# A change to a kernel

A Trainium2 kernel in raw Bass. Each change is traced through the code before it is run; then its result is given, and at the end why.

## The inputs

From the reference program:

~~~python
kernel_name = 'mk_perceiver_d2_seqx_r8_99e5c0'
~~~

The reference program's inputs, by name, type and shape:

~~~text
x: float32 [16, 64, 128]
ctx_1024: float32 [16, 1601, 128]
mask_Bx1x1xS2_ff0: float32 [16, 1, 1, 1601]
L0_xattn_Wq: float32 [128, 128]
L0_xattn_bq: float32 [128]
L0_xattn_Wk: float32 [128, 128]
L0_xattn_bk: float32 [128]
L0_xattn_Wv: float32 [128, 128]
L0_xattn_bv: float32 [128]
L0_attn_W_Q: float32 [128, 128]
L0_attn_W_K: float32 [128, 128]
L0_attn_W_V: float32 [128, 128]
L0_attn_W_o: float32 [128, 128]
L0_ffn_gate: float32 [128, 8]
L0_ffn_experts_w1: float32 [8, 128, 512]
L0_ffn_experts_w2: float32 [8, 512, 128]
L0_ffn_experts_w3: float32 [8, 128, 512]
L1_xattn_cq_w: float32 [128, 128]
L1_xattn_cq_b: float32 [128]
L1_xattn_ck_w: float32 [128, 128]
L1_xattn_ck_b: float32 [128]
L1_xattn_cv_w: float32 [128, 128]
L1_xattn_cv_b: float32 [128]
L1_xattn_co_w: float32 [128, 128]
L1_xattn_co_b: float32 [128]
L1_xattn_co_g: float32 [128]
L1_xattn_co_be: float32 [128]
L1_xattn_sq_w: float32 [128, 128]
L1_xattn_sq_b: float32 [128]
L1_xattn_sk_w: float32 [128, 128]
L1_xattn_sk_b: float32 [128]
L1_xattn_sv_w: float32 [128, 128]
L1_xattn_sv_b: float32 [128]
L1_xattn_so_w: float32 [128, 128]
L1_xattn_so_b: float32 [128]
L1_xattn_so_g: float32 [128]
L1_xattn_so_be: float32 [128]
L1_xattn_fi_w: float32 [128, 512]
L1_xattn_fi_b: float32 [512]
L1_xattn_fo_w: float32 [512, 128]
L1_xattn_fo_b: float32 [128]
L1_xattn_fo_g: float32 [128]
L1_xattn_fo_be: float32 [128]
L1_attn_key: float32 [256, 2, 128]
L1_attn_value: float32 [256, 2, 128]
L1_attn_in_w: float32 [384, 128]
L1_attn_in_b: float32 [384]
L1_attn_out_w: float32 [128, 128]
L1_attn_out_b: float32 [128]
L1_ffn_W_router: float32 [128, 8]
L1_ffn_b_router: float32 [8]
L1_ffn_W1: float32 [8, 128, 512]
L1_ffn_b1: float32 [8, 512]
L1_ffn_W2: float32 [8, 512, 128]
L1_ffn_b2: float32 [8, 128]
~~~

## The kernel

This version passes the check below. Parts that the changes do not touch are left out, as marked.

~~~python
from contextlib import ExitStack
import concourse.bass as bass
from concourse import mybir
F32 = mybir.dt.float32
F32R = mybir.dt.float32r
U32 = mybir.dt.uint32
ALU = mybir.AluOpType
ACT = mybir.ActivationFunctionType
AX = mybir.AxisListType.X
ABSMAX = bass.bass_isa.ReduceOp.max
BATCH, SEQ, DIM = 16, 64, 128
TOKENS = BATCH * SEQ
PAIRS = TOKENS // 128
HEADS, HD = 16, 8
KEYS = 1601
FULL = KEYS // 128
TAIL = KEYS - FULL * 128
KT = FULL + 1
KPAD = KEYS + 1
CHUNKS = [(0, 512), (512, 512), (1024, 512), (1536, KPAD - 1536)]
ROUNDS = PAIRS // 2
EXPERTS, FF = 8, 512
FC = FF // 128
EPS = 1e-5
QMAX = 127.0
ROUND = 12582912.0
NEG = -1e30
# ... lines 28 to 30 left out
    def __init__(self, sem, steps):
        self.sem, self.at, self.n = sem, {s: k + 1 for k, s in enumerate(steps)}, len(steps)
        assert len(self.at) == self.n
        self.steps, self.next = list(steps), 0
    def done(self, ins, step):
        assert self.steps[self.next] == step, (step, self.steps[self.next])
        self.next = (self.next + 1) % self.n
        ins.then_inc(self.sem, 1)
    def value(self, step, i=0):
        return i * self.n + self.at[step]
def build(nc, A, out, scratch, mask_parts):
    ctx = ExitStack()
    with ctx:
        def sb(name, shape, dt=F32):
            return ctx.enter_context(nc.sbuf_tensor(name, shape, dt))
        def sem(name):
            return ctx.enter_context(nc.semaphore(name))
        PS = ctx.enter_context(nc.psum_tensor("PS", [128, 8 * 512], F32))
        def bank(k, n=512, parts=128):
            return PS[0:parts, 512 * k:512 * k + n]
        consts = sb("consts", [128, C_END])
        ident = consts[:, C_ID:C_ID + 128]
# ... lines 53 to 57 left out
        W = {}
# ... lines 59 to 66 left out
        W["L1_ffn_W_router"] = sb("w_router", [128, EXPERTS])
        W["L1_ffn_b2"] = sb("w_b2", [EXPERTS, 128])
        co_w = sb("co_w", [128, 2, 128])
        COLS = {}
# ... lines 71 to 74 left out
        ROWS = {}
# ... lines 76 to 81 left out
        xT_all = sb("xT_all", [128, TOKENS])
        tok_w = sb("tok_w", [128, PAIRS, EXPERTS])
# ... lines 84 to 105 left out
        KS = [sb("KS0", [128, 4, KPAD], F32R)[:, :, :],
              sb("KS1", [128, 4, KPAD], F32R)[:, :, :]]
        qh, ql = kh[:, 0:TOKENS], kl[:, 0:TOKENS]
        QS = sb("QS", [128, 4, TOKENS], F32R)
        QB = [sb(f"QB{b}", [128, 1024], F32R) for b in range(2)]
        VA = [value_area.rearrange("p (k h c) -> p k h c", k=KT, h=HEADS // 2),
              early[:, :].rearrange("p (k h c) -> p k h c", k=KT, h=HEADS // 2)]
        PT = sb("PT", [128, 2, 1024])
# ... lines 114 to 125 left out
        w1 = expert_area[:, 0:2 * FF].rearrange("p (j f) -> p j f", j=2)
# ... lines 127 to 148 left out
        LANE = [dict(kbd=tail_area[:, 0:2048], pr=tail_area[:, 2048:3072], prT=prT[:, :],
# ... lines 150 to 154 left out
        X = ctxT[:, :, :].rearrange("p b k -> p (b k)")[:, 0:3 * TOKENS].rearrange("p (s t) -> p s t", s=3)
# ... lines 156 to 166 left out
        w_tT = prT[0:EXPERTS, :]
        P = {}
        def progress(name, steps):
            P[name] = Progress(sem(name), steps)
        def at(eng, name, step, i=0):
            eng.wait_ge(P[name].sem, P[name].value(step, i))
# ... lines 173 to 178 left out
        state = {"links": 0, "base": 0}
        def link(ins):
            ins.then_inc(dve_link, 1)
            state["links"] += 1
            nc.vector.wait_ge(dve_link, state["base"] + state["links"])
        def vdone(ins, name, step, i=0):
            P[name].done(ins, step)
            at(nc.vector, name, step, i)
        def in_loop(i, per_round, body):
            base, start = state["base"], state["links"]
            state["base"], state["links"] = base + start + i * per_round, 0
            body()
            assert state["links"] == per_round, (state["links"], per_round)
            state["base"], state["links"] = base, start
        def apart():
            nc.vector.memset(blank[:, :], 0.0)
        def apart_g(n, k):
            if not isinstance(n, int):
                nc.gpsimd.tensor_tensor(blank_g[:, k:k + 1], consts[:, 0:1], consts[:, 0:1], ALU.mult)
        V, T, S, G = nc.vector, nc.tensor, nc.scalar, nc.gpsimd
        def mm(o, l, r, start=True, stop=True, **k):
            return T.matmul(o, l, r, start=start, stop=stop, **k)
        def ln_all_vector(r, src, dst):
# ... lines 202 to 206 left out
            V.wait_ge(ln_stats, 2 * PAIRS * (r + 1))
            V.tensor_scalar(var_all[:, :].unsqueeze(2), mv_all[:, :, 1:2], EPS, None, ALU.add).then_inc(ln_var, 1)
            V.wait_ge(ln_rstd, r + 1)
            for t in range(PAIRS):
# ... lines 211 to 213 left out
        def ln_all_gpsimd(r):
            G.wait_ge(ln_var, r + 1)
            G.tensor_tensor(rstd_all[:, :], var_all[:, :], minus_half.broadcast_to([128, PAIRS]), ALU.pow).then_inc(ln_rstd, 1)
        def transpose_vector(r):
            for h in range(2):
                V.wait_ge(ln_T, 2 * r + h + 1)
                V.tensor_copy(xT_all[:, 512 * h:512 * h + 512], bank(6 + h)).then_inc(ln_xT, 1)
        def transpose_tensor(r, src):
            for h in range(2):
                for t in range(4):
                    last = T.transpose(PS[:, 512 * (6 + h) + 128 * t:512 * (6 + h) + 128 * t + 128], src[:, 4 * h + t, :], ident)
                last.then_inc(ln_T, 1)
# ... lines 226 to 238 left out
        def transpose_heads():
            for h in range(2):
                for t in range(4):
                    last = T.transpose(PS[:, 512 * (6 + h) + 128 * t:512 * (6 + h) + 128 * t + 128], t_all[:, 4 * h + t, :], ident)
                last.then_inc(heads_T, 1)
# ... lines 244 to 250 left out
            def scores(i, lane):
                L, n = LANE[lane], str(lane)
                at(T, st + "_k" + n, "kbd", i)
                at(T, st + "_g" + n, "kbd", i)
                for g in range(2):
                    for c in range(2):
                        last = mm(PS[SEQ * g:SEQ * g + SEQ, 512 * (L["bank"] + c):512 * (L["bank"] + c) + 512],
                                  L["q"][:, SEQ * g:SEQ * g + SEQ], L["kbd"][:, 1024 * g + 512 * c:1024 * g + 512 * c + 512])
                P[st + "_s" + n].done(last, "s")
            def two_tiles(i):
                for lane in range(2):
                    L, n = LANE[lane], str(lane)
                    at(T, st + "_a" + n, "exp", i)
                    for b in range(8):
                        last = T.transpose(PS[:, 512 * (L["bank"] + 2) + 128 * b:512 * (L["bank"] + 2) + 128 * b + 128],
                                           L["pr"][:, 128 * b:128 * b + 128], ident)
                    P[st + "_p" + n].done(last, "pT")
                    if not (isinstance(i, int) and i == ROUNDS - 1):
                        scores(i + 1, lane)
                    at(T, st + "_a" + n, "pT", i)
                    for g in range(2):
                        for b in range(8):
                            last = mm(PS[SEQ * g:SEQ * g + SEQ, 512 * (L["bank"] + 2) + 18 * b:512 * (L["bank"] + 2) + 18 * b + 18],
                                      L["prT"][:, 128 * b + SEQ * g:128 * b + SEQ * g + SEQ],
                                      L["values"][:, 144 * g + 18 * b:144 * g + 18 * b + 18])
                    P[st + "_o" + n].done(last, "o")
# ... lines 277 to 282 left out
        def heads_done(eng, st):
            if st == "a1":
                at(eng, st + "_v", "o")
            else:
                for lane in "01":
                    at(eng, st + "_v" + lane, "o", ROUNDS - 1)
        def attn_scalar(st, scale=1.0):
            with S.Fori(0, PAIRS // 2) as i:
                for lane in range(2):
                    at(S, st + f"_v{lane}", "sub", i)
                    P[st + f"_a{lane}"].done(S.activation(LANE[lane]["pr"], LANE[lane]["pr"], ACT.Exp, scale=scale), "exp")
                    P[st + f"_a{lane}"].done(
                        S.activation(LANE[lane]["values"].rearrange("p (b c) -> p b c", c=18)[:, :, 0:16],
                                     V_all[:, bass.ds(512 * i + 256 * lane, 256)].rearrange("p (b c) -> p b c", c=16),
                                     ACT.Copy), "values")
                    at(S, st + f"_p{lane}", "pT", i)
                    b = 512 * (LANE[lane]["bank"] + 2)
                    P[st + f"_a{lane}"].done(S.activation(LANE[lane]["prT"], PS[:, b:b + 1024], ACT.Copy), "pT")
        def spread_keys(eng, dst, tile, g):
            hm = head_mask.unsqueeze(2).broadcast_to([128, HEADS, SEQ])
            src = K_all[:, bass.ds(128 * tile + SEQ * g, SEQ)].unsqueeze(1).broadcast_to([128, HEADS, SEQ])
            return eng.tensor_tensor(dst[:, 1024 * g:1024 * g + 1024].rearrange("p (h k) -> p h k", h=HEADS), src, hm, ALU.mult)
        def attn_gpsimd(st):
            with G.Fori(0, PAIRS // 2) as i:
                for lane in range(2):
                    at(G, st + f"_k{lane}", "q", i)
                    apart_g(i, lane)
                    P[st + f"_g{lane}"].done(spread_keys(G, LANE[lane]["kbd"], 2 * i + lane, 1), "kbd")
# ... lines 311 to 332 left out
                P[st + "_v"].done(V.tensor_tensor(t_all, t_all, v_bias, ALU.add), "o")
# ... lines 334 to 337 left out
        def heads_vector(st, mask, unit=None):
# ... lines 339 to 341 left out
            def keys(i, lane):
                L = LANE[lane]
                vdone(V.tensor_copy(L["q"], Q_all[:, bass.ds(256 * i + 128 * lane, 128)]), st + f"_k{lane}", "q", i)
                P[st + f"_k{lane}"].done(spread_keys(V, L["kbd"], 2 * i + lane, 0), "kbd")
            def subtract_max(i, lane):
                L = LANE[lane]
                at(V, st + f"_s{lane}", "s", i)
                sc = PS[:, 512 * L["bank"]:512 * L["bank"] + 1024].rearrange("p (h k) -> p h k", h=HEADS)
                p3 = L["pr"].rearrange("p (h k) -> p h k", h=HEADS)
                if mask is not None:
                    link(V.tensor_tensor(p3, sc, mask.unsqueeze(1).broadcast_to([128, HEADS, SEQ]), ALU.add))
                    sc = p3
                link(V.reduce_max(L["smax"], sc, AX))
                P[st + f"_v{lane}"].done(V.tensor_tensor(p3, sc, L["smax"].unsqueeze(2).broadcast_to([128, HEADS, SEQ]),
                                                         ALU.subtract), "sub")
            def normalise(i, lane):
                L = LANE[lane]
                at(V, st + f"_o{lane}", "o", i)
                blocks = PS[:, 512 * (L["bank"] + 2):512 * (L["bank"] + 2) + 144].rearrange("p (b c) -> p b c", c=18)
                s2 = L["ssum"].rearrange("p (b h) -> p b h", h=2)
                link(V.reciprocal(s2, blocks[:, :, 16:18]))
                if unit is not None:
                    link(V.tensor_scalar(L["ssum"], L["ssum"], unit, None, ALU.mult))
                P[st + f"_v{lane}"].done(
                    V.tensor_tensor(t_all[:, bass.ds(2 * i + lane, 1), :].rearrange("p t (b h d) -> p (t b) h d", b=8, h=2),
                                    blocks[:, :, 0:16].rearrange("p b (h d) -> p b h d", h=2),
                                    s2.unsqueeze(3).broadcast_to([128, 8, 2, HD]), ALU.mult), "o")
            def two_tiles(i):
                for lane in range(2):
                    subtract_max(i, lane)
                    if not (isinstance(i, int) and i == ROUNDS - 1):
                        keys(i + 1, lane)
                    if lane == 1:
                        normalise(i, 0)
                    elif not (isinstance(i, int) and i == 0):
                        normalise(i - 1, 1)
            for lane in range(2):
                keys(0, lane)
            at(V, st + "_p", "V")
            vdone(V.tensor_tensor(V_all.rearrange("p (g c) -> p g c", g=2 * PAIRS),
                                  PS[:, 2048:4096].rearrange("p (g c) -> p g c", g=2 * PAIRS),
                                  consts[:, C_VM2:C_VM2 + 128].unsqueeze(1).broadcast_to([128, 2 * PAIRS, 128]), ALU.mult),
                  st + "_v", "V")
            two_tiles(0)
            with V.Fori(0, ROUNDS - 2) as i:
                in_loop(i, PER[st], lambda: two_tiles(i + 1))
            state["links"] += (ROUNDS - 2) * PER[st]
            two_tiles(ROUNDS - 1)
            normalise(ROUNDS - 1, 1)
        def route_tensor(st, r, gate, b2=None):
            for t in range(PAIRS):
                if t % 4 == 0:
                    T.wait_ge(ln_xT, 2 * r + t // 4 + 1)
                last = mm(PS[:, EXPERTS * t:EXPERTS * (t + 1)], xT_all[:, 128 * t:128 * t + 128], gate)
            P[st + "_p"].done(last, "log")
            if b2 is None:
                return
            at(T, st + "_v", "w")
            for t in range(PAIRS):
                last = T.transpose(PS[0:EXPERTS, 1024 + 128 * t:1152 + 128 * t], tok_w[:, t, :], ident)
            P[st + "_p"].done(last, "wT")
            at(T, st + "_v", "wT")
            for t in range(PAIRS):
                last = mm(PS[:, 2048 + 128 * t:2176 + 128 * t], w_tT[:, 128 * t:128 * t + 128], b2)
            P[st + "_p"].done(last, "b2")
        def route_scalar(st):
            at(S, st + "_v", "gap")
            P[st + "_a"].done(S.activation(gates[:, 2, :, :], gates[:, 1, :, :], ACT.Exp), "gate")
        def route_vector(st, bias=None):
            at(V, st + "_p", "log")
            logits = PS[:, 0:EXPERTS * PAIRS].rearrange("p (t e) -> p t e", t=PAIRS)
            if bias is None:
                link(V.tensor_copy(lg[:, :, :], logits))
            else:
                link(V.tensor_tensor(lg[:, :, :], logits, bias.unsqueeze(1).broadcast_to([128, PAIRS, EXPERTS]), ALU.add))
            found = 2 * PAIRS * int(st[1])
            for t in range(PAIRS):
                V.max(top8[:, t, :], lg[:, t, :]).then_inc(top_found, 1)
            V.wait_ge(top_found, found + PAIRS)
            for t in range(PAIRS):
                V.max_index(topi[:, t, :], top8[:, t, :], lg[:, t, :]).then_inc(top_found, 1)
            V.wait_ge(top_found, found + 2 * PAIRS)
            link(V.tensor_copy(gates[:, 0, :, :], topi[:, :, 0:2]))
            vdone(V.tensor_tensor(gates[:, 1, :, :], top8[:, :, 0:2], top8[:, :, 0:1].broadcast_to([128, PAIRS, 2]), ALU.subtract),
                  st + "_v", "gap")
            at(V, st + "_a", "gate")
            link(V.reduce_sum(den[:, :], gates[:, 2, :, :], AX))
            link(V.reciprocal(den[:, :], den[:, :]))
            link(V.tensor_tensor(gates[:, 3, :, :], gates[:, 2, :, :], den[:, :].unsqueeze(2).broadcast_to([128, PAIRS, 2]), ALU.mult))
            every = [128, PAIRS, EXPERTS]
            for k, dst in enumerate((hot[:, :, :], tok_w[:, :, :])):
                link(V.tensor_tensor(dst, iota8.unsqueeze(1).broadcast_to(every), gates[:, 0, :, k:k + 1].broadcast_to(every), ALU.is_equal))
                link(V.tensor_tensor(dst, dst, gates[:, 3, :, k:k + 1].broadcast_to(every), ALU.mult))
            vdone(V.tensor_tensor(tok_w[:, :, :], tok_w[:, :, :], hot[:, :, :], ALU.add), st + "_v", "w")
        CH = range(FC)
        JT = [(j, t) for j in range(2) for t in range(2)]
        EXPERT_STEPS = []
# ... lines 439 to 441 left out
        def step_name(kind, n, c):
            return "%s%d%d" % (kind, *JT[n]) + ("" if c is None else str(c))
        def moe_progress(name, gated):
            progress(name + "_p", [step_name(*step) for step in EXPERT_STEPS])
            progress(name + "_a", [step_name(*step) for step in EXPERT_STEPS if step[0] == "h"])
            progress(name + "_v", ["w0", "w1"] + [step_name(*step) for step in EXPERT_STEPS if gated or step[0] == "y"])
            progress(name + "_x", ["hi", "lo"])
            progress(name + "_g", [f"{w}{part}{j}" for j in range(2) for w in (("w1", "w3") if gated else ("w1",))
                                   for part in ("hi", "lo")])
            P[name + "_w"] = [sem(name + f"_weights{j}") for j in range(2)]
        def moe_gpsimd(name, gated, i):
            for j in range(2):
                G.wait_ge(P[name + "_w"][j], 48 * i + 48)
                for k, w in enumerate((w1, w3) if gated else (w1,)):
                    hi, lo = split_w[j][k]
                    P[name + "_g"].done(G.tensor_tensor(hi, w[:, j, :], one.broadcast_to([128, FF]), ALU.mult), f"w{2 * k + 1}hi{j}")
                    at(G, name + "_g", f"w{2 * k + 1}hi{j}", i)
                    P[name + "_g"].done(G.tensor_tensor(lo, w[:, j, :], hi, ALU.subtract), f"w{2 * k + 1}lo{j}")
        def split_tokens(name, r):
            V.wait_ge(ln_xT, 2 * r + 2)
            vdone(V.tensor_copy(split_x[0], xT_all[:, :]), name + "_x", "hi")
            P[name + "_x"].done(V.tensor_tensor(split_x[1], xT_all[:, :], split_x[0], ALU.subtract), "lo")
        def moe_load(name, srcs, e, j):
            W1, W3, W2, B1 = srcs
            ld = P[name + "_w"][j]
            def dma(dst, src):
                nc.sync.dma_start(dst, src).then_inc(ld, 16)
            dma(w1[:, j, :], W1[bass.ds(e, 1), :, :].rearrange("e h f -> (e h) f"))
            dma(w2[:, j, :, :], W2[bass.ds(e, 1), :, :].rearrange("e (c p) n -> p (e c) n", p=128))
            if W3 is not None:
                dma(w3[:, j, :], W3[bass.ds(e, 1), :, :].rearrange("e h f -> (e h) f"))
            else:
                dma(b1[:, j, :], B1[bass.ds(e, 1), :].rearrange("e (c p) -> p (e c)", p=128))
        def moe_sync(sp, name, srcs):
            for j in range(2):
                moe_load(name, srcs, j, j)
            with sp.Fori(0, EXPERTS // 2 - 1) as i:
                for j in range(2):
                    at(sp, name + "_p", f"y{j}1", i)
                    moe_load(name, srcs, 2 * i + 2 + j, j)
        def moe_tensor(name, gated, i):
            used = name + ("_v" if gated else "_a")
            for kind, n, c in EXPERT_STEPS:
                j, t = JT[n]
                if kind == "h":
                    if c >= 2:
                        at(T, used, step_name("h", n, c - 2), i)
                    elif n:
                        at(T, used, step_name("h", n - 1, c + 2), i)
                    elif c == 0:
                        at(T, name + "_v", "w1", i)
                    if t == 0 and c == 0:
                        at(T, name + "_g", f"w{3 if gated else 1}lo{j}", i)
                    toks = slice(512 * t, 512 * t + 512)
                    for k in range(2 if gated else 1):
                        o = bank(2 * (c % 2) + k)
                        hi, lo = (part[:, 128 * c:128 * c + 128] for part in split_w[j][k])
                        mm(o, hi, split_x[0][:, toks], stop=False)
                        mm(o, hi, split_x[1][:, toks], start=False, stop=False)
                        last = mm(o, lo, split_x[0][:, toks], start=False)
                    P[name + "_p"].done(last, step_name("h", n, c))
                    continue
                at(T, used, step_name("h", n, 3), i)
                if n >= 2:
                    at(T, name + "_v", step_name("y", n - 2, None), i)
                for q in range(4):
                    for c in CH:
                        last = mm(PS[:, 512 * (4 + t) + q * 128:512 * (4 + t) + (q + 1) * 128],
                                  hidT[n % 2][:, c, q * 128:(q + 1) * 128], w2[:, j, c, :], start=c == 0, stop=c == FC - 1)
                P[name + "_p"].done(last, step_name("y", n, None))
        def moe_scalar(name, gated, i):
            for kind, n, c in EXPERT_STEPS:
                if kind == "y":
                    continue
                at(S, name + "_p", step_name("h", n, c), i)
                if gated:
                    ins = S.activation(g_act[:, c % 2, :], bank(2 * (c % 2)), ACT.Silu)
                else:
                    j = JT[n][0]
                    ins = S.activation(hidT[n % 2][:, c, :], bank(2 * (c % 2)), ACT.Relu, bias=b1[:, j, c:c + 1])
                P[name + "_a"].done(ins, step_name("h", n, c))
        def moe_vector(name, gated, i):
            for j in range(2):
                vdone(V.tensor_copy(wcol[:, j, :].unsqueeze(2), tok_w[:, :, bass.ds(2 * i + j, 1)]), name + "_v", f"w{j}", i)
            for kind, n, c in EXPERT_STEPS:
                j, t = JT[n]
                if kind == "h":
                    if gated:
                        at(V, name + "_a", step_name("h", n, c), i)
                        P[name + "_v"].done(V.tensor_tensor(hidT[n % 2][:, c, :], g_act[:, c % 2, :],
                                                            bank(2 * (c % 2) + 1), ALU.mult), step_name("h", n, c))
                    continue
                at(V, name + "_p", step_name("y", n, None), i)
                for q in range(4):
                    last = V.scalar_tensor_tensor(x[:, 4 * t + q, :],
                                                  PS[:, 512 * (4 + t) + q * 128:512 * (4 + t) + (q + 1) * 128],
                                                  wcol[:, j, 4 * t + q:4 * t + q + 1], x[:, 4 * t + q, :],
                                                  ALU.mult, ALU.add)
                    if q < 3:
                        link(last)
                vdone(last, name + "_v", step_name("y", n, None), i)
        QUANT = ["wi", "wo", "X", "Q", "O", "Y"]
        TG = [(0, 4), (4, 4), (8, 4), (12, 1)]
        progress("pre_p", ["WqT", "WvT"])
        progress("pre_v", ["WqT", "WvT"])
        CT = [(b, g) for b in range(2) for g in range(4)]
# ... lines 548 to 555 left out
        for st in ("a0", "a1", "a2"):
# ... lines 557 to 566 left out
        for st in ("r0", "r1"):
# ... lines 568 to 577 left out
        CS = range(len(CHUNKS))
        MAXIMA = [(p, c) for p in range(8) for c in CS]
# ... lines 580 to 627 left out
        WLOADS = []
# ... lines 629 to 640 left out
        FIRST = [w for w in WLOADS if w[0] in (W["L0_xattn_Wq"], W["L0_xattn_Wk"], W["L0_xattn_Wv"],
                                               COLS["L0_xattn_bq"], COLS["L0_xattn_bk"], ROWS["L0_xattn_bv"])]
        WLOADS = [w for w in WLOADS if w not in FIRST]
        N_W = len(WLOADS) + 16
        def pairs(eng, pair):
            with eng.Fori(0, 3) as i:
                pair(2 * i, 0)
                pair(2 * i + 1, 1)
            pair(6, 0)
            pair(7, 1)
        def slots(eng, slot):
            for n in (-2, -1, 0, 1):
                slot(n, n % 2)
            with eng.Fori(0, 5) as i:
                slot(2 * i + 2, 0)
                slot(2 * i + 3, 1)
            for n in (12, 13, 14, 15, 16):
                slot(n, n % 2)
        BESIDE = {k: ([], None) for k in range(KT)}
# ... lines 660 to 664 left out
        def present(item, n):
            c = isinstance(n, int)
            if item == "sum":
                return not (c and n < 1)
            if item[0] == "k":
                return not (c and n > 13)
            return not (c and (n < -1 or n > 14))
        def maxima(n, k, part=None):
            m = [item for item in BESIDE[k][0] if present(item, n)]
            return m if part is None else (m[:2], m[2:])[part]
        def side(n, k):
            item = BESIDE[k][1]
            return [item] if item and present(item, n) else []
# ... lines 678 to 697 left out
        def load_pair(n, q):
            for b in range(2):
                row = ctx_in[bass.ds(2 * n + b, 1), :, :].rearrange("b k d -> (b k) d")
                nc.sync.dma_start(ctx_nat[q][:, b, 0:FULL, :], row[0:FULL * 128, :].rearrange("(p t) d -> p t d", t=FULL)
                                  ).then_inc(ctx_loaded[q], 16)
                nc.sync.dma_start(ctx_nat[q][0:TAIL, b, FULL, :], row[FULL * 128:KEYS, :]).then_inc(ctx_loaded[q], 16)
        def load_context(n, q):
            nc.sync.dma_start(ctxT[:, q, 0:KEYS], scratch[bass.ds(n, 1), :, :].rearrange("b p k -> (b p) k")
                              ).then_inc(ctxT_loaded[q], 16)
# ... lines 707 to 749 left out
            def save(n):
                for b in range(2):
                    at(sp, "ct_a", f"ct{b}3", n)
                    sp.dma_start(scratch[bass.ds(2 * n + b, 1), :, :].rearrange("b p k -> (b p) k"), ctxT[:, b, 0:KEYS]
                                 ).then_inc(ctxT_saved[b], 16)
            def save_and_load(n, q):
                save(n + 1)
                at(sp, "ca_p", "pc", n)
                load_pair(n + 2, q)
# ... lines 759 to 812 left out
            def all_max(k, step, stage):
                at(G, stage, step)
                P["q_all"].done(G.partition_all_reduce(gmax[:, k:k + 1], amax[:, k:k + 1], 128, ABSMAX),
                                QUANT[k])
# ... lines 817 to 868 left out
        def _(act):
            act.wait_ge(first_loads, 16 * len(FIRST))
            act.wait_ge(consts_loaded, 16)
            def copy_context(b, g, n):
                if g == 0 and not (isinstance(n, int) and n < 1):
                    act.wait_ge(ctxT_saved[b], 16 * n)
                    at(S, "ca_p", "s", n - 1)
                at(S, "ct_p", f"ct{b}{g}", n)
                w = 512 if g < 3 else TAIL
                P["ct_a"].done(S.activation(ctxT[:, b, 512 * g:512 * g + w], bank(4 + g % 2, w), ACT.Copy), f"ct{b}{g}")
            def pair(n, q):
                for m, (b, g) in enumerate(CT):
                    if m == 3:
                        at(S, "ca_v", "max", n)
                        P["ca_a"].done(S.activation(P0, PS[:, 0:KEYS], ACT.Exp, bias=l0s[:, 3:4],
                                                    scale=float(DIM) ** -0.5, accum_out=l0s[:, 4:5]), "exp")
                    if not (isinstance(n, int) and n > 6):
                        copy_context(b, g, n + 1)
            for b, g in CT:
                copy_context(b, g, 0)
            pairs(act, pair)
            for stack in KS:
                S.activation(stack.rearrange("p g k -> p (g k)"), consts[:, C_KROW:C_KROW + 1].broadcast_to([128, 4 * KPAD]),
                             ACT.Copy).then_inc(stacks_ready, 1)
            act.wait_ge(loads, 16 * N_W)
            attn_scalar("a0")
            route_scalar("r0")
            with act.Fori(0, EXPERTS // 2) as i:
                moe_scalar("e0", True, i)
            act.wait_ge(P["e0_v"].sem, EXPERTS // 2 * P["e0_v"].n)
            S.activation(QS[:, :, :].rearrange("p g t -> p (g t)"), consts[:, C_QROW:C_QROW + 1].broadcast_to([128, 4 * TOKENS]),
                         ACT.Copy).then_inc(stacks_ready, 1)
            act.wait_ge(qs_stacked, 16 * 12)
            act.wait_ge(consts_ready, 3)
            def empty(item, n, q):
                if item[0] == "v":
                    g = int(item[1])
                    k0, k = TG[g]
# ... lines 907 to 910 left out
                if item[0] == "k":
# ... lines 912 to 915 left out
                    if c == 0 and not (isinstance(n, int) and n < -1):
                        for g in range(4):
                            act.wait_ge(ks_stacked[g], 48 * (n + 2))
                    P["keys_a"].done(S.activation(kh[:, c0:c0 + cw], bank(7, cw), ACT.Identity,
                                                  bias=COLS["L1_xattn_ck_b"][:, 0:1]), f"kh{c}")
            def slot(n, q):
                c = isinstance(n, int)
                for k in range(KT):
# ... lines 924 to 938 left out
                    for item in side(n, k):
                        empty(item, n, q)
            slots(act, slot)
            attn_scalar("a1")
            for c in range(FC):
                for h in range(2):
                    at(S, "ff_p", f"f{c}{h}")
                    P["ff_a"].done(S.activation(hid[:, c, 512 * h:512 * h + 512], bank(2 * (c % 2) + h), ACT.Gelu,
                                                bias=COLS["L1_xattn_fi_b"][:, c:c + 1]), f"f{c}{h}")
            attn_scalar("a2", unit[:, 0:1])
            route_scalar("r1")
            with act.Fori(0, EXPERTS // 2) as i:
                moe_scalar("e1", False, i)
        @block.tensor
        def _(pe):
            pe.wait_ge(first_loads, 16 * len(FIRST))
            pe.wait_ge(consts_loaded, 16)
            P["pre_p"].done(T.transpose(bank(6, 128), W["L0_xattn_Wq"][:, :], ident), "WqT")
            P["pre_p"].done(T.transpose(bank(7, 128), W["L0_xattn_Wv"][:, :], ident), "WvT")
            at(T, "pre_v", "WvT")
            pe.wait_ge(ln_xn, PAIRS)
            transpose_tensor(0, u_all)
            for h in range(2):
                pe.wait_ge(ln_xT, h + 1)
                P["q0_p"].done(mm(bank(h), WqT[:, :], xT_all[:, 512 * h:512 * h + 512]), f"q{h}")
            for h in range(2):
                at(T, "q0_v", f"q{h}")
# ... lines 966 to 970 left out
            def transpose_context(b, g, n, q):
                m = 4 * b + g
                if m == 0:
                    pe.wait_ge(ctx_loaded[q], 32 * (n - q) + 64)
                if m >= 2:
                    at(T, "ct_a", "ct%d%d" % CT[m - 2], n)
# ... lines 977 to 984 left out
            def probabilities(g, n):
                if g == 0:
                    at(T, "ca_a", "exp", n)
                if g >= 2:
                    at(T, "ca_v", f"p{g - 2}", n)
                k0, k = TG[g]
                rows = 128 if g < 3 else TAIL
                for j in range(k):
                    o = 512 * (6 + g % 2) + 128 * j
                    last = T.transpose(PS[0:rows, o:o + 128], P0[:, (k0 + j) * 128:(k0 + j) * 128 + rows], ident)
                P["ca_p"].done(last, f"p{g}")
            def pair(n, q):
# ... lines 997 to 1021 left out
                at(T, "ca_v", "pc", n)
                P["ca_p"].done(mm(PS[:, 1792:1920], pcT[:, :], WvT[:, :]), "y")
            at(T, "q0_v", "qk")
            for b, g in CT:
                transpose_context(b, g, 0, 0)
            pairs(pe, pair)
            pe.wait_ge(loads, 16 * N_W)
            pe.wait_ge(ln_xn, 2 * PAIRS)
            transpose_tensor(1, u_all)
            attn_tensor("a0", 1, *(W["L0_attn_W_" + n][:, :] for n in "QKVo"))
            pe.wait_ge(ln_xn, 3 * PAIRS)
            transpose_tensor(2, u_all)
            route_tensor("r0", 2, W["L0_ffn_gate"][:, :])
            at(T, "r0_v", "w")
            at(T, "e0_x", "lo")
            with pe.Fori(0, EXPERTS // 2) as i:
                moe_tensor("e0", True, i)
            pe.wait_ge(P["e0_v"].sem, 4 * P["e0_v"].n)
            pe.wait_ge(consts_ready, 3)
            pe.wait_ge(ln_xn, 4 * PAIRS)
            transpose_tensor(3, u_all)
            for h in range(2):
                pe.wait_ge(ln_xT, 6 + h + 1)
                P["q3_p"].done(mm(bank(h), W["L1_xattn_cq_w"][:, :], xT_all[:, 512 * h:512 * h + 512]), f"q{h}")
            def beside(item, n, q):
                if item[0] != "m":
                    bank7_free(item, n)
                if item == "sum":
                    at(T, "acc_a", "acc", n - 1)
                    P["sum_p"].done(mm(bank(7, 256), consts[:, C_SEL:C_SEL + 128], acc_sb), "sum")
                elif item[0] == "v":
                    g = int(item[1])
# ... lines 1054 to 1059 left out
                elif item[0] == "k":
                    c0, cw = CHUNKS[int(item[1])]
                    cw = min(cw, KEYS - c0)
                    if item == "k0":
                        pe.wait_ge(ctxT_loaded[q], 8 * (n + 2 - q) + 16)
                    P["keys_p"].done(mm(bank(7, cw), W["L1_xattn_ck_w"][:, :], ctxT[:, q, c0:c0 + cw]), item)
                elif item == "nm":
                    at(T, "max_v", "nm", n + 1)
                    P["max_p"].done(T.transpose(bank(7, 128, 8), nm[:, :], ident), "nm")
                else:
                    p, c = int(item[1]), int(item[2])
                    m = 4 * p + c
                    if m == 0:
                        at(T, "qb_g", "qb", n + 1)
                        pe.wait_ge(mask_stacked, 16 * (n + 2))
                    if c == 0 and p % 2 == 0:
                        pe.wait_ge(ks_stacked[p // 2], 48 * (n + 2))
                    if m >= 2:
                        at(T, "max_v", "m%d%d" % MAXIMA[m - 2], n + 1)
# ... lines 1079 to 1096 left out
            def slot(n, q):
                c = isinstance(n, int)
                for k in range(KT):
                    if not (c and (n < 0 or n > 15)):
                        rows = 128 if k < FULL else TAIL
                        par = (k + q) % 2
                        if k == 0:
                            pe.wait_ge(nm_stacked, 32 * (n + 1))
                        if k >= 2:
                            at(T, "exp_a", f"e{k - 2}", n)
# ... lines 1107 to 1131 left out
            for c in range(FC):
                for h in range(2):
                    pe.wait_ge(ln_xT, 10 + h + 1)
                    if c >= 2:
                        at(T, "ff_a", f"f{c - 2}{h}")
# ... lines 1137 to 1148 left out
            P["qw_p"].done(T.transpose(bank(3, 128), W["L1_attn_out_w"][:, :], ident), "woT")
            pe.wait_ge(ln_xn, 8 * PAIRS)
            transpose_tensor(6, u_all)
            pe.wait_ge(ln_xT, 14)
            for s_ in range(3):
                for h in range(2):
                    P["qx_p"].done(mm(bank(2 * s_ + h), WiT[:, s_, :], xT_all[:, 512 * h:512 * h + 512]), f"X{s_}{h}")
            at(T, "qo_v", "V")
            heads_tensor("a2", X[:, 2, :], ident)
            at(T, "qo_v", "Oint")
            transpose_heads()
            pe.wait_ge(heads_copied, 6)
            for t in range(PAIRS):
                last = mm(PS[:, 128 * t:128 * t + 128], K_all[:, 128 * t:128 * t + 128], WoT)
            P["qo_p"].done(last, "y")
            pe.wait_ge(ln_xn, 9 * PAIRS)
            transpose_tensor(7, u_all)
            route_tensor("r1", 7, W["L1_ffn_W_router"][:, :], W["L1_ffn_b2"][:, :])
            at(T, "r1_v", "end")
            at(T, "e1_x", "lo")
            with pe.Fori(0, EXPERTS // 2) as i:
                moe_tensor("e1", False, i)
        @block.vector
        def _(dve):
            dve.wait_ge(first_loads, 16 * len(FIRST))
            dve.wait_ge(consts_loaded, 16)
            dve.wait_ge(x_loaded, 16)
            at(V, "pre_p", "WqT")
            vdone(V.tensor_copy(WqT[:, :], bank(6, 128)), "pre_v", "WqT")
            at(V, "pre_p", "WvT")
            vdone(V.tensor_copy(WvT[:, :], bank(7, 128)), "pre_v", "WvT")
            flat = "p t d -> p (t d)"
            def rows_of(name):
                return ROWS[name][:, :].unsqueeze(1).broadcast_to([128, PAIRS, 128])
            x_now = x[:, :, :]
            ln_all_vector(0, x, u_all)
# ... lines 1185 to 1193 left out
            def copy_queries(n, q):
                P["qk_v"].done(V.tensor_copy(l0qk[:, q, :], l0qk_all[:, bass.ds(128 * n, 128)]), "qk")
# ... lines 1196 to 1217 left out
            def quant_scale(k):
                at(V, "q_all", QUANT[k])
                link(V.tensor_scalar(qscale[:, k:k + 1], gmax[:, k:k + 1], 1.0 / QMAX, 1e-8, ALU.mult, ALU.max))
                link(V.reciprocal(qinv[:, k:k + 1], qscale[:, k:k + 1]))
            def quantise(t, k):
                link(V.tensor_scalar(t, t, qinv[:, k:k + 1], ROUND, ALU.mult, ALU.add))
                link(V.tensor_scalar(t, t, ROUND, QMAX, ALU.subtract, ALU.min))
                return V.tensor_scalar(t, t, -QMAX - 1.0, None, ALU.max)
            def largest(k, src):
                return V.reduce_max(amax[:, k:k + 1], src, AX, apply_absolute_value=True)
            def weights_largest():
                dve.wait_ge(loads, 16 * N_W)
                vdone(largest(0, wi), "qw_v", "wi")
                vdone(largest(1, wo), "qw_v", "wo")
            def weights_quantised():
                quant_scale(0)
                link(quantise(wi, 0))
                quant_scale(1)
                vdone(quantise(wo, 1), "qw_v", "quantised")
# ... lines 1237 to 1240 left out
                def two_pairs():
                    pair(2 * i, 0)
                    pair(2 * i + 1, 1)
# ... lines 1244 to 1248 left out
            transpose_vector(1)
            dve.wait_ge(mask_split, 3)
            dve.wait_ge(loads, 16 * N_W)
            for b in range(2):
                dve.wait_ge(ctxT_saved[b], 16 * PAIRS)
            attn_vector("a0", None, None, None, causal)
            y8 = PS[:, 0:1024].rearrange("p (t d) -> p t d", t=PAIRS)
            link(V.tensor_tensor(x_now, x_now, y8, ALU.add))
            ln_all_vector(2, x, u_all)
            transpose_vector(2)
            split_tokens("e0", 2)
            route_vector("r0")
            with dve.Fori(0, EXPERTS // 2) as i:
                in_loop(i, PER["e0"], lambda: moe_vector("e0", True, i))
            state["links"] += EXPERTS // 2 * PER["e0"]
            def add_bias(b):
                link(V.tensor_tensor(u_all[:, :, :], u_all[:, :, :], rows_of(b), ALU.add))
            def post_norm(y, g, be, r):
                link(V.tensor_tensor(t_all, y, u_all[:, :, :], ALU.add))
                ln_all_vector(r, t_all, t_all)
                link(V.tensor_tensor(t_all, t_all, rows_of(g), ALU.mult))
                return V.tensor_tensor(u_all[:, :, :], t_all, rows_of(be), ALU.add)
            def beside(item, n, q):
                if item == "sum":
                    at(V, "sum_p", "sum", n - 1)
                    if not (isinstance(n, int) and n < 2):
                        at(V, "fin_g", "on", n - 2)
                    P["sum_v"].done(V.reciprocal(rsum, bank(7, 256)), "sum")
# ... lines 1277 to 1293 left out
            def slot(n, q):
                for k in range(KT):
                    passed = side(n, k - 1) if k else []
                    for item in passed + maxima(n, k) if k == 2 else maxima(n, k, 0) + passed + maxima(n, k, 1):
                        beside(item, n, q)
            ln_all_vector(3, x, u_all)
            transpose_vector(3)
            for h in range(2):
                at(V, "q3_p", f"q{h}")
                vdone(V.tensor_scalar(PT[:, 0, 512 * h:512 * h + 512], bank(h), COLS["L1_xattn_cq_b"][:, 0:1], HD ** -0.5,
                                      ALU.add, ALU.mult), "q3_v", f"qf{h}")
            dve.wait_ge(mask_saved, 32)
            vdone(V.tensor_copy(qh, PT[:, 0, :]), "q3_v", "qh")
            vdone(V.tensor_tensor(ql, PT[:, 0, :], qh, ALU.subtract), "q3_v", "ql")
            dve.wait_ge(qs_stacked, 16 * 12)
            add_bias("L1_xattn_co_b")
            slots(dve, slot)
# ... lines 1311 to 1321 left out
            link(post_norm(y8, "L1_xattn_fo_g", "L1_xattn_fo_be", 6))
            V.tensor_tensor(x_now, x_now, u_all[:, :, :], ALU.add).then_inc(x_updated, 1)
            dve.wait_ge(x_updated, 1)
            at(V, "qw_p", "woT")
            for c in range(3):
# ... lines 1327 to 1355 left out
            for h in range(2):
                dve.wait_ge(heads_T, 4 + h + 1)
                V.tensor_copy(K_all.rearrange("p (l s) -> p s l", l=BATCH)[:, 32 * h:32 * h + 32, :],
                              bank(6 + h).rearrange("p (s l) -> p s l", l=BATCH)).then_inc(heads_copied, 1)
            at(V, "qo_p", "y")
            link(V.scalar_tensor_tensor(Y_all, PS[:, 0:1024].rearrange("p (t d) -> p t d", t=PAIRS), unit[:, 1:2],
                                        rows_of("L1_attn_out_b"), ALU.mult, ALU.add))
            Yf = Y_all.rearrange("p t d -> p (t d)")
            vdone(largest(5, Yf), "qx_v", "Y")
            quant_scale(5)
            link(quantise(Yf, 5))
            xf = x[:, :, :].rearrange("p t d -> p (t d)")
            vdone(V.scalar_tensor_tensor(xf, Yf, qscale[:, 5:6], xf, ALU.mult, ALU.add), "qx_v", "x")
            ln_all_vector(8, x, u_all)
            transpose_vector(7)
            split_tokens("e1", 7)
            route_vector("r1", router_b[:, :])
            at(V, "r1_p", "wT")
            vdone(V.tensor_copy(w_tT, PS[0:EXPERTS, 1024:2048]), "r1_v", "wT")
            at(V, "r1_p", "b2")
            vdone(V.tensor_tensor(x_now, x_now, PS[:, 2048:3072].rearrange("p (t d) -> p t d", t=PAIRS), ALU.add), "r1_v", "end")
            with dve.Fori(0, EXPERTS // 2) as i:
                in_loop(i, PER["e1"], lambda: moe_vector("e1", False, i))
SCHEDULE = ((1, "sum", 0), (2, "v0", 3), (3, "v1", 4), (4, "v2", 4), (5, "v3", 4), (6, "k0", 4),
            (7, "k1", 4), (8, "k2", 4), (9, "k3", 5), (10, "nm", 0))
PER = {"ca": 8, "a0": 6, "e0": 12, "a1": 4, "a2": 8, "e1": 12}
def constants():
    import numpy as np
    c = np.zeros((128, C_END), np.float32)
    p = np.arange(128)
    c[:, C_ID:C_ID + 128] = np.eye(128)
    c[:, C_HM:C_HM + 16] = p[:, None] // HD == np.arange(16)[None]
# ... lines 1388 to 1401 left out
NAMES = [
# ... lines 1403 to 1411 left out
def kernel(**inputs):
# ... lines 1413 to 1418 left out
    aps = {name: nc.dram_tensor("in_" + name, a.shape, F32, kind="ExternalInput").ap() for name, a in arrays.items()}
    out = nc.dram_tensor("out_0", (BATCH, SEQ, DIM), F32, kind="ExternalOutput").ap()
    scratch = nc.dram_tensor("context_transposed", (BATCH, 128, KEYS), F32, kind="Internal").ap()
    mask_parts = nc.dram_tensor("mask_parts", (2, BATCH, KPAD), F32, kind="Internal").ap()
# ... lines 1423 to 1426 left out
~~~

## The check

Each version is built for the chip and then run in the instruction-level simulator with its race detector on. The run must end, and the outputs must be finite and agree with the reference within bounds. A version can fail by a data race, a semaphore race, a deadlock, NaN or inf, wrong values, a read of memory that it has not written, or a refusal by the build. The simulator fills memory that was never written with NaN and refuses most reads of bytes that still belong to an earlier tile.

## Change 1, to the kernel above

~~~diff
--- before.py
+++ after.py
@@ -388,28 +388,28 @@
             state["links"] += (ROUNDS - 2) * PER[st]
             two_tiles(ROUNDS - 1)
             normalise(ROUNDS - 1, 1)
-        def route_tensor(st, r, gate, b2=None):
+        def route_tensor(st, r, gate):
             for t in range(PAIRS):
                 if t % 4 == 0:
                     T.wait_ge(ln_xT, 2 * r + t // 4 + 1)
-                last = mm(PS[:, EXPERTS * t:EXPERTS * (t + 1)], xT_all[:, 128 * t:128 * t + 128], gate)
+                last = mm(bank(4)[:, EXPERTS * t:EXPERTS * (t + 1)], xT_all[:, 128 * t:128 * t + 128], gate)
             P[st + "_p"].done(last, "log")
-            if b2 is None:
-                return
-            at(T, st + "_v", "w")
+        def weights_transposed():
+            at(T, "r1_v", "w")
             for t in range(PAIRS):
-                last = T.transpose(PS[0:EXPERTS, 1024 + 128 * t:1152 + 128 * t], tok_w[:, t, :], ident)
-            P[st + "_p"].done(last, "wT")
-            at(T, st + "_v", "wT")
+                last = T.transpose(PS[0:EXPERTS, 3072 + 128 * t:3200 + 128 * t], tok_w[:, t, :], ident)
+            P["r1_p"].done(last, "wT")
+        def biases_weighted():
+            at(T, "r1_v", "wT")
             for t in range(PAIRS):
-                last = mm(PS[:, 2048 + 128 * t:2176 + 128 * t], w_tT[:, 128 * t:128 * t + 128], b2)
-            P[st + "_p"].done(last, "b2")
+                last = mm(PS[:, 3072 + 128 * t:3200 + 128 * t], w_tT[:, 128 * t:128 * t + 128], W["L1_ffn_b2"][:, :])
+            P["r1_p"].done(last, "b2")
         def route_scalar(st):
             at(S, st + "_v", "gap")
             P[st + "_a"].done(S.activation(gates[:, 2, :, :], gates[:, 1, :, :], ACT.Exp), "gate")
         def route_vector(st, bias=None):
             at(V, st + "_p", "log")
-            logits = PS[:, 0:EXPERTS * PAIRS].rearrange("p (t e) -> p t e", t=PAIRS)
+            logits = bank(4, EXPERTS * PAIRS).rearrange("p (t e) -> p t e", t=PAIRS)
             if bias is None:
                 link(V.tensor_copy(lg[:, :, :], logits))
             else:
@@ -479,7 +479,7 @@
                 for j in range(2):
                     at(sp, name + "_p", f"y{j}1", i)
                     moe_load(name, srcs, 2 * i + 2 + j, j)
-        def moe_tensor(name, gated, i):
+        def moe_tensor(name, gated, i, beside={}):
             used = name + ("_v" if gated else "_a")
             for kind, n, c in EXPERT_STEPS:
                 j, t = JT[n]
@@ -488,7 +488,7 @@
                         at(T, used, step_name("h", n, c - 2), i)
                     elif n:
                         at(T, used, step_name("h", n - 1, c + 2), i)
-                    elif c == 0:
+                    elif c == 0 and not isinstance(i, int):
                         at(T, name + "_v", "w1", i)
                     if t == 0 and c == 0:
                         at(T, name + "_g", f"w{3 if gated else 1}lo{j}", i)
@@ -500,8 +500,11 @@
                         mm(o, hi, split_x[1][:, toks], start=False, stop=False)
                         last = mm(o, lo, split_x[0][:, toks], start=False)
                     P[name + "_p"].done(last, step_name("h", n, c))
+                    beside.get((n, c), lambda: None)()
                     continue
                 at(T, used, step_name("h", n, 3), i)
+                if n == 0 and isinstance(i, int):
+                    at(T, name + "_v", "w1", i)
                 if n >= 2:
                     at(T, name + "_v", step_name("y", n - 2, None), i)
                 for q in range(4):
@@ -509,7 +512,7 @@
                         last = mm(PS[:, 512 * (4 + t) + q * 128:512 * (4 + t) + (q + 1) * 128],
                                   hidT[n % 2][:, c, q * 128:(q + 1) * 128], w2[:, j, c, :], start=c == 0, stop=c == FC - 1)
                 P[name + "_p"].done(last, step_name("y", n, None))
-        def moe_scalar(name, gated, i):
+        def moe_scalar(name, gated, i, beside={}):
             for kind, n, c in EXPERT_STEPS:
                 if kind == "y":
                     continue
@@ -520,9 +523,11 @@
                     j = JT[n][0]
                     ins = S.activation(hidT[n % 2][:, c, :], bank(2 * (c % 2)), ACT.Relu, bias=b1[:, j, c:c + 1])
                 P[name + "_a"].done(ins, step_name("h", n, c))
-        def moe_vector(name, gated, i):
+                beside.get((n, c), lambda: None)()
+        def moe_vector(name, gated, i, first=lambda: None):
             for j in range(2):
                 vdone(V.tensor_copy(wcol[:, j, :].unsqueeze(2), tok_w[:, :, bass.ds(2 * i + j, 1)]), name + "_v", f"w{j}", i)
+            first()
             for kind, n, c in EXPERT_STEPS:
                 j, t = JT[n]
                 if kind == "h":
@@ -892,9 +897,9 @@
                              ACT.Copy).then_inc(stacks_ready, 1)
             act.wait_ge(loads, 16 * N_W)
             attn_scalar("a0")
-            route_scalar("r0")
-            with act.Fori(0, EXPERTS // 2) as i:
-                moe_scalar("e0", True, i)
+            moe_scalar("e0", True, 0, {(0, 1): lambda: route_scalar("r0")})
+            with act.Fori(0, EXPERTS // 2 - 1) as i:
+                moe_scalar("e0", True, i + 1)
             act.wait_ge(P["e0_v"].sem, EXPERTS // 2 * P["e0_v"].n)
             S.activation(QS[:, :, :].rearrange("p g t -> p (g t)"), consts[:, C_QROW:C_QROW + 1].broadcast_to([128, 4 * TOKENS]),
                          ACT.Copy).then_inc(stacks_ready, 1)
@@ -946,9 +951,9 @@
                     P["ff_a"].done(S.activation(hid[:, c, 512 * h:512 * h + 512], bank(2 * (c % 2) + h), ACT.Gelu,
                                                 bias=COLS["L1_xattn_fi_b"][:, c:c + 1]), f"f{c}{h}")
             attn_scalar("a2", unit[:, 0:1])
-            route_scalar("r1")
-            with act.Fori(0, EXPERTS // 2) as i:
-                moe_scalar("e1", False, i)
+            moe_scalar("e1", False, 0, {(0, 1): lambda: route_scalar("r1")})
+            with act.Fori(0, EXPERTS // 2 - 1) as i:
+                moe_scalar("e1", False, i + 1)
         @block.tensor
         def _(pe):
             pe.wait_ge(first_loads, 16 * len(FIRST))
@@ -1032,10 +1037,10 @@
             pe.wait_ge(ln_xn, 3 * PAIRS)
             transpose_tensor(2, u_all)
             route_tensor("r0", 2, W["L0_ffn_gate"][:, :])
-            at(T, "r0_v", "w")
             at(T, "e0_x", "lo")
-            with pe.Fori(0, EXPERTS // 2) as i:
-                moe_tensor("e0", True, i)
+            moe_tensor("e0", True, 0)
+            with pe.Fori(0, EXPERTS // 2 - 1) as i:
+                moe_tensor("e0", True, i + 1)
             pe.wait_ge(P["e0_v"].sem, 4 * P["e0_v"].n)
             pe.wait_ge(consts_ready, 3)
             pe.wait_ge(ln_xn, 4 * PAIRS)
@@ -1163,11 +1168,11 @@
             P["qo_p"].done(last, "y")
             pe.wait_ge(ln_xn, 9 * PAIRS)
             transpose_tensor(7, u_all)
-            route_tensor("r1", 7, W["L1_ffn_W_router"][:, :], W["L1_ffn_b2"][:, :])
-            at(T, "r1_v", "end")
+            route_tensor("r1", 7, W["L1_ffn_W_router"][:, :])
             at(T, "e1_x", "lo")
-            with pe.Fori(0, EXPERTS // 2) as i:
-                moe_tensor("e1", False, i)
+            moe_tensor("e1", False, 0, {(0, 3): weights_transposed, (1, 1): biases_weighted})
+            with pe.Fori(0, EXPERTS // 2 - 1) as i:
+                moe_tensor("e1", False, i + 1)
         @block.vector
         def _(dve):
             dve.wait_ge(first_loads, 16 * len(FIRST))
@@ -1258,9 +1263,10 @@
             transpose_vector(2)
             split_tokens("e0", 2)
             route_vector("r0")
-            with dve.Fori(0, EXPERTS // 2) as i:
-                in_loop(i, PER["e0"], lambda: moe_vector("e0", True, i))
-            state["links"] += EXPERTS // 2 * PER["e0"]
+            moe_vector("e0", True, 0)
+            with dve.Fori(0, EXPERTS // 2 - 1) as i:
+                in_loop(i, PER["e0"], lambda: moe_vector("e0", True, i + 1))
+            state["links"] += (EXPERTS // 2 - 1) * PER["e0"]
             def add_bias(b):
                 link(V.tensor_tensor(u_all[:, :, :], u_all[:, :, :], rows_of(b), ALU.add))
             def post_norm(y, g, be, r):
@@ -1370,12 +1376,15 @@
             transpose_vector(7)
             split_tokens("e1", 7)
             route_vector("r1", router_b[:, :])
-            at(V, "r1_p", "wT")
-            vdone(V.tensor_copy(w_tT, PS[0:EXPERTS, 1024:2048]), "r1_v", "wT")
-            at(V, "r1_p", "b2")
-            vdone(V.tensor_tensor(x_now, x_now, PS[:, 2048:3072].rearrange("p (t d) -> p t d", t=PAIRS), ALU.add), "r1_v", "end")
-            with dve.Fori(0, EXPERTS // 2) as i:
-                in_loop(i, PER["e1"], lambda: moe_vector("e1", False, i))
+            def biases_added():
+                at(V, "r1_p", "wT")
+                P["r1_v"].done(V.tensor_copy(w_tT, PS[0:EXPERTS, 3072:4096]), "wT")
+                at(V, "r1_p", "b2")
+                vdone(V.tensor_tensor(x_now, x_now, PS[:, 3072:4096].rearrange("p (t d) -> p t d", t=PAIRS), ALU.add),
+                      "r1_v", "end")
+            moe_vector("e1", False, 0, biases_added)
+            with dve.Fori(0, EXPERTS // 2 - 1) as i:
+                in_loop(i, PER["e1"], lambda: moe_vector("e1", False, i + 1))
 SCHEDULE = ((1, "sum", 0), (2, "v0", 3), (3, "v1", 4), (4, "v2", 4), (5, "v3", 4), (6, "k0", 4),
             (7, "k1", 4), (8, "k2", 4), (9, "k3", 5), (10, "nm", 0))
 PER = {"ca": 8, "a0": 6, "e0": 12, "a1": 4, "a2": 8, "e1": 12}
~~~

### Trace

1. Hunks, in order.
   - `route_tensor`: logits move from bank 0 to bank 4. The `b2` tail becomes `weights_transposed` (PS[0:8, 3072:4096], banks 6 and 7) and `biases_weighted` (PS[:, 3072:4096]).
   - `route_vector`: reads the logits from `bank(4, 64)`.
   - `moe_tensor`: gets `beside`. The `w1` wait of an int `i` moves from h(0,0) to y of n == 0.
   - `moe_scalar`: gets `beside`. `moe_vector` gets `first`, called after w0 and w1.
   - Scalar block: round 0 is unrolled with `route_scalar` after h(0,1), and the loop has 3 trips with `i + 1`.
   - Tensor block: the same unrolling. The waits for `r0_v` "w" and `r1_v` "end" are removed, and the hooks sit at (0,3) and (1,1) of e1.
   - Vector block: the same unrolling, link totals adjusted, and `biases_added` reads banks 6 and 7 and writes `w_tT` and `x`.

2. Link counts. `moe_vector` links q = 0, 1, 2 in each of four y steps, 12 in all, which equals PER["e0"] and PER["e1"]. The unrolled call adds 12 to `state["links"]`. `in_loop` then bases trip i at start + 12·i, and 3·12 follows for e0. The total is 48, as before. e1 has no printed link after it.

3. Progress counts. Each moe Progress cycles through all n steps in the unrolled call, so `next` returns to 0 before the loop body is built. The loop waits use `(i + 1) * n + at`. Trip 0 waits for round 1, trip 1 for round 2, trip 2 for round 3. The highest expert column is 2·3 + 1 = 7, inside 8. The final e0 wait of 4·n still matches 1 + 3 rounds.

4. Order of `done` on the r-semaphores. For r1, Tensor does "log", "wT", "b2"; Vector does "gap", "w", "wT", "end"; Scalar does "gate". These are the orders of the earlier version, and each printed signaller is one engine.

5. Can bank 4 still be in use when the logits arrive? `route_tensor` waits for `ln_xT`, raised by `transpose_vector` after the layer norm, which follows Vector's read of `y8` (r0) or of the qo product (r1). Those follow the attention results that drained the high banks. The LANE bank numbers are left out, but Vector's `normalise` of both lanes precedes. The first half of the logits needs only the first `ln_xT` step; Vector may then be copying bank 7, a different bank. No conflict.

6. Can y of n = 0 overwrite logits still being read? JT[0] has t = 0, so y goes to bank 4. Tensor now executes `at(T, name + "_v", "w1", i)` before it. Vector reads the logits in a linked instruction, and raises w1 later. The wait closes this. y of n = 1 uses bank 5, and n = 2 waits for y of n = 0.

7. First h steps without the router's wait. e0 h(0,0) writes banks 0 and 1, h(0,1) banks 2 and 3. The last readers of banks 0 and 1 were the `y8` add, before `ln_xT`; the logits are no longer there. Banks 2 and 3 were drained by attention earlier. Operands are `split_x`, covered by the retained `at(T, "e0_x", "lo")`, and `split_w`, covered by the `_g` wait. For e1, banks 0 and 2 are free through the same chain. In e1 Scalar reads `b1`; G raises `_g` only after 48 on the weights semaphore, which is all three loads, b1 among them. Closed.

8. Deadlock in e0? Scalar finishes h(0,0) and h(0,1), whose matmuls need no Vector moe step, then waits for "gap". Vector reaches "gap" from the logits alone and waits for "gate"; Scalar gives it. Vector then gives "w", w0, w1 and the h(0,0) product, which releases Tensor's h(0,2). `g_act` has two slots, c % 2, and Scalar's third write needs Tensor's h(0,2), which waited for Vector's read of slot 0. No cycle and no overwrite.

9. Deadlock in e1? `used` is `e1_a`. h(0,2) waits for Scalar h(0,0) and h(0,3) for Scalar h(0,1), both ahead of `route_scalar`. Tensor then waits for "w" in `weights_transposed`. Scalar is by then in `route_scalar`, fed by Vector alone. Vector goes on through w0 and w1 to the `r1_p` "wT" wait; Tensor supplies it after "w". Tensor's h(1,0) and h(1,1) need Scalar h(0,2) and h(0,3), both available once `route_scalar` is over. The order of EXPERT_STEPS is partly left out: if y of n = 0 falls before (1,1), it needs only w1, raised before `first()`. y of n = 2 needs Vector past `biases_added`, but (1,1) comes earlier in either sensible order. No cycle.

10. Banks 6 and 7 in e1. The `transpose_tensor(7)` results were read before both `ln_xT` steps, which `route_tensor` awaited. Transposes write 8 partitions; Vector copies them and raises "wT" on the copy itself. `biases_weighted` waits for that before overwriting the same banks. Vector's add waits for "b2", attached to the last matmul; the PSUM page of the Trainium skill says matmul writes land in issue order, so one increment covers all eight. No later printed moe write touches banks 6 and 7, so losing the "end" wait exposes nothing. Each 128-column product is a single start matmul, so cleared bits elsewhere in the bank lose no sum.

11. `P["r1_v"].done(...)` without Vector's own wait for "wT": does Vector next touch `w_tT`? It does not; it waits for `b2`, which Tensor gives only after "wT". The `x` add is a `vdone`, so the first `scalar_tensor_tensor` on `x` sees it landed. Operands are legal: one PSUM input for Vector in SBUF or PSUM reads, float32 throughout.

12. Later rounds. h(0,0) of round i + 1 waits for w1 of that round, which follows all of the previous round's Vector work. Bank and `hidT` reuse is as ordered as before. Reloads by `moe_sync` still wait for y{j}1.

13. SBUF overlap question. Scalar now writes `g_act` or `hidT[0]` while Vector uses `lg`, `top8`, `gates`, `hot` and `router_b`, and in e1 before `w_tT` (inside `prT`) is written and read. Their placement lies in left-out lines, so this cannot be decided; no printed line makes them share.

14. Weighing. No printed line yields a fault. The riskiest new access is the first y write into bank 4 where the logits lie, closed by `if n == 0 and isinstance(i, int): at(T, name + "_v", "w1", i)`. The remaining doubt is an unseen alias of `hidT` or `g_act` with routing buffers, which would be a race. The forecast is that the version passes.

Verdict before the run: it passes the check (chance of passing: 82 in 100).

### Result

The version passed the check.

## Why change 1 passed

A near version deadlocked:

~~~text
DeadlockException: Deadlock detected!
simulate(): machine quiescent with 28 timeline(s) still parked — deadlock:
  core 0 I-1113: parked on SemWait { wait: SyncWait { sync_type: semaphore, id: 218, ant_name: Some("e0_p"), wait_mode: sem_ge_imm, wait_value: Some(1), wait_reg: None }, receive_overhead_ns: 8 }
  core 0 I-2810: parked on SemWait { wait: SyncWait { sync_type: semaphore, id: 165, ant_name: Some("r0_v"), wait_mode: sem_ge_imm, wait_value: Some(2), wait_reg: None }, receive_overhead_ns: 12 }
[cut]
~~~

From that version to this one:

~~~diff
--- before.py
+++ after.py
@@ -1038,5 +1038,4 @@
             transpose_tensor(2, u_all)
             route_tensor("r0", 2, W["L0_ffn_gate"][:, :])
-            at(T, "r0_v", "w")
             at(T, "e0_x", "lo")
             moe_tensor("e0", True, 0)
~~~

The place most easily broken is the handshake between the three queues. In e0, `route_scalar("r0")` now sits behind h(0,0) and h(0,1) in Scalar's order, so Tensor must reach those matmuls without anything that depends on the gate. In this version, after `route_tensor`, it waits only for `at(T, "e0_x", "lo")` and the weight split. `split_tokens` precedes `route_vector` on Vector, so "lo" needs no gate.

The near version kept `at(T, "r0_v", "w")` in front of `moe_tensor("e0", True, 0)`. Its message shows a wait for `e0_p` at 1, which is h(0,0), and a wait for `r0_v` at 2, which is "w" after "gap". The engines are not named; from the code they are Scalar and Tensor. Vector, by the code, waits for "gate", which Scalar would give only after h(0,1). That closes the cycle: Tensor, Vector, Scalar, Tensor.

Before the change, the deleted wait, like the "w1" wait, kept h(0,0) away from the logits in bank 0. Moving them to bank 4 clears banks 0 and 1 for h(0,0), and the "w1" wait before y of n = 0 protects bank 4. The deciding rule comes from the code: each queue is in order, and no wait may depend on an increment behind it in a cycle.

The trace in hindsight. The forecast was right. Step 8 decided it for e0: h(0,0) and h(0,1) need no Vector moe step, so Scalar reaches `route_scalar`. Step 9 does the same for e1, where "w" is awaited only after h(0,3). Step 6 closes the bank 4 reuse.

Step 3 is false in "Each moe Progress cycles through all n steps in the unrolled call": that holds for `_p`, `_a` and `_v`; `_x` is signalled in `split_tokens` and `_g` in `moe_gpsimd`. The conclusion stands.

Step 9 is false in "it needs only w1": y of n = 0 also waits for Scalar's h(0,3) through `at(T, used, step_name("h", n, 3), i)`. Scalar gives that once `route_scalar` is over, so there is still no cycle.

Step 5 rested on left-out LANE banks, step 9 partly on the left-out order of EXPERT_STEPS, and step 13 on left-out buffer placement. The run settles these doubts for the simulator; a chip was not run.

To carry over. When a step is moved behind other work on one engine's queue, follow every wait ahead of that work on the other engines, and check that none depends on the moved step. When a wait is deleted to break such a cycle, find which remaining line orders each buffer it had protected.
